# A change to a kernel

A Trainium2 kernel in raw Bass. Each change is traced through the code before it is run; then its result is given, and at the end why.

## The reference

~~~python
import numpy as np
import jax
import jax.numpy as jnp
def _softmax(x, axis=-1):
    return jax.nn.softmax(x, axis=axis)
def _gelu(x):
    return jax.nn.gelu(x, approximate=True)
def _silu(x):
    return jax.nn.silu(x)
def _sigmoid(x):
    return jax.nn.sigmoid(x)
def _layernorm(x, axis=-1, eps=1e-05):
    m = jnp.mean(x, axis=axis, keepdims=True)
    v = jnp.var(x, axis=axis, keepdims=True)
    return (x - m) / jnp.sqrt(v + eps)
def _scatter_add(tgt, idx, src, axis=0):
    return tgt.at[idx].add(src)
def _segment_sum(src, seg, n):
    return jax.ops.segment_sum(src, seg, n)
kernel_name = 'mk_adj_preln_d1_adj_r2_ccd68d'
def setup_inputs(seed: int=0):
    np.random.seed(seed)
    _w = jnp.asarray
    def _rec_inputs():
        import jax
        import jax.numpy as jnp
        _gk = jax.random.key(seed)
        x = -9.806e-05 + 1 * jax.random.normal(jax.random.fold_in(_gk, 1), (4096, 64), jnp.float32)
        _a = jax.random.bernoulli(jax.random.fold_in(_gk, 2), 0.00390625, (4096, 4096))
        _a = jnp.logical_or(_a, jnp.swapaxes(_a, -1, -2))
        _a = jnp.logical_or(_a, jnp.eye(4096, dtype=bool))
        _af = _a.astype(jnp.float32)
        adj = _af
        return (x, adj)
    x, adj = _rec_inputs()
    def _L0_gnn_setup():
        import jax, jax.numpy as jnp
        import numpy as np
        N, D_IN, D_OUT = (4096, 64, 64)
        MAX_NEIGH = 100
        DECAY = 0.5
        key = jax.random.key(seed)
        k1, k2, k3, k4 = jax.random.split(key, 4)
        stdv = 1.0 / np.sqrt(D_OUT)
        inputs = {'input': jax.random.normal(k1, (N, D_IN), dtype=jnp.float32), 'adj': jax.random.randint(k2, (N, N), 0, 2).astype(jnp.float32), 'weight': jax.random.uniform(k3, (D_IN, D_OUT), minval=-stdv, maxval=stdv, dtype=jnp.float32), 'bias': jax.random.uniform(k4, (D_OUT,), minval=-stdv, maxval=stdv, dtype=jnp.float32)}
        return inputs
    _L0_gnn_all = _L0_gnn_setup()
    _L0_gnn_in = {k: v for k, v in _L0_gnn_all.items() if k in ('weight', 'bias')}
    del _L0_gnn_all
    return {'x': x, 'adj': adj, 'L0_gnn_weight': _L0_gnn_in['weight'], 'L0_gnn_bias': _L0_gnn_in['bias']}
def reference(x, adj, L0_gnn_weight, L0_gnn_bias):
    import jax
    import jax.numpy as jnp
    def _L0_gnn_ref(input, adj, weight, bias):
        import jax, jax.numpy as jnp
        import numpy as np
        N, D_IN, D_OUT = (4096, 64, 64)
        MAX_NEIGH = 100
        DECAY = 0.5
        support = input @ weight
        mask = (adj != 0).astype(support.dtype)
        rank = jnp.cumsum(mask, axis=1)
        deg = rank[:, -1:]
        k = jnp.minimum(deg, float(MAX_NEIGH))
        pos = rank - (deg - k)
        w = mask * jnp.where(pos > 0, DECAY ** (k - pos), 0.0)
        out = w @ support + bias
        return out
    h = jnp.maximum(_layernorm(x, axis=-1), 0.0)
    x = x + _L0_gnn_ref(h, adj, L0_gnn_weight, L0_gnn_bias)
    return x
_drawn_inputs = setup_inputs
def setup_inputs(seed=0):
    import zlib
    import numpy as np
    out = dict(_drawn_inputs(seed))
    spreads = {}
    factors = {}
    for name, (base, spread) in spreads.items():
        noise = np.random.default_rng([zlib.crc32(name.encode()), seed]).standard_normal(out[name].shape)
        drawn = base * np.exp(spread * noise) if base else spread * noise
        out[name] = jnp.asarray(drawn.astype(out[name].dtype))
    for name, factor in factors.items():
        out[name] = (out[name] * factor).astype(out[name].dtype)
    return out
~~~

## The kernel

This version passes the check below.

~~~python
from contextlib import ExitStack
import concourse.bass as bass
from concourse import mybir
F32 = mybir.dt.float32
BF16 = mybir.dt.bfloat16
I16 = mybir.dt.int16
ALU = mybir.AluOpType
ACT = mybir.ActivationFunctionType
AX_X = mybir.AxisListType.X
P = 128
RT = 2
W = 124
CARRY = P - W
G3 = 3
PANEL_GROUPS = [3, 3, 3, 2]
PANELS = len(PANEL_GROUPS)
MAX_NEIGH = 100
EPS = 1e-5
EXP_BITS = 128
SHIFT = 127 - MAX_NEIGH
OFF = 8192.0
BITS0 = EXP_BITS * (MAX_NEIGH - OFF)
def gnn_layer(nc, x, adj, weight, bias, out):
    N, D = x.shape
    NT = N // P
    BI = RT * P
    NB = N // BI
    NC = (N - P) // W + 1
    NG = NC // G3
    NQ = NC - 1
    assert NQ * W + P == N and NG * G3 == NC and sum(PANEL_GROUPS) == NG and NQ % CARRY == 0 and NB % 2 == 0
    GW = G3 * W
    PW = max(PANEL_GROUPS) * GW + CARRY
    SP3 = 3 * D
    LAG = 4
    LC = NG + LAG
    LG = LC + 2
    KP = NQ // 2
    HALF = KP * W
    ST = KP + 1
    LN = [(0, KP // 2), (KP // 2, ST)]
    RUN = KP // 2
    XB = 4
    TOTALS = {3: (1, 9), 7: (9, 21)}
    group0 = [sum(PANEL_GROUPS[:q]) for q in range(PANELS)]
    panel_of = [q for q in range(PANELS) for _ in range(PANEL_GROUPS[q])]
    adj_v = adj.rearrange("(b t p) c -> b p t c", t=RT, p=P)
    out_v = out.rearrange("(b t p) d -> b p t d", t=RT, p=P)
    x_v = x.rearrange("(t p) d -> p t d", p=P)
    with ExitStack() as ctx:
        def sb(name, shape, dt):
            return ctx.enter_context(nc.sbuf_tensor(name, shape, dt))
        def psum(name, shape, dt):
            return ctx.enter_context(nc.psum_tensor(name, shape, dt))
        def sem(name):
            return ctx.enter_context(nc.semaphore(name))
        panel = sb("panel", [P, 2 * PANELS, RT, PW], F32)
        panel_hi = panel[:].rearrange("p q t c -> p (q t c)").bitcast(BF16).rearrange(
            "p (q t c h) -> p q t c h", q=2 * PANELS, t=RT, h=2)[:, :, :, :, 1]
        mask = sb("mask", [P, 2, NC, BI], BF16)
        right = sb("right", [P, 2, BI], BF16)
        wts = sb("wts", [P, NG, G3, BI], I16)
        wts_bf = wts[:].rearrange("p g k i -> p (g k i)").bitcast(BF16).rearrange(
            "p (g k i) -> p g k i", g=NG, k=G3)
        supp = sb("supp", [P, NC, 3, D], BF16)
        ident = sb("ident", [P, P], BF16)
        ident_f = sb("ident_f", [P, P], F32)
        tri = sb("tri", [P, P], BF16)
        tri_last = sb("tri_last", [P, P], BF16)
        ones = sb("ones", [P, P], BF16)
        left = sb("left", [P, 2 * NQ], BF16)
        wsb = sb("wsb", [P, 2, D], F32)
        bias_sb = sb("bias_sb", [P, D], F32)
        xs = sb("xs", [P, NT, D], F32)
        xb = sb("xb", [P, NT, D], F32)
        xr = sb("xr", [P, 2, ST, D], F32)
        xc = sb("xc", [P, 2, ST, D], F32)
        sq = sb("sq", [P, 2, ST, D], F32)
        hn = sb("hn", [P, ST, 2, D], F32)
        hT = sb("hT", [P, ST, P], F32)
        s_r = sb("s_r", [P, 2, RUN, 2, D], F32)
        stat = sb("stat", [P, 7, 2, ST], F32)
        root_of_0 = sb("root_of_0", [D, 1], F32)
        agg = sb("agg", [P, RT, SP3], F32)
        part = sb("part", [P, 2, RT, D], F32)
        res = sb("res", [P, RT, D], F32)
        ps_t = psum("ps_t", [P, 2, 1024], BF16)
        ps_c = psum("ps_c", [P, 2, 1024], F32)
        ps_o = psum("ps_o", [P, 512], F32)
        ps_r = psum("ps_r", [P, 512], F32)
        panel_in = [sem(f"panel_in{q}") for q in range(2 * PANELS)]
        xr_in = [sem(f"xr_in{g}") for g in range(2)]
        w_zero = sem("w_zero")
        x_in = [sem(f"x_in{g}") for g in range(XB)]
        w_in = sem("w_in")
        bias_in = sem("bias_in")
        consts = sem("consts")
        ln_step = sem("ln_step")
        ln_centred = sem("ln_centred")
        ln_mean = sem("ln_mean")
        ln_square = sem("ln_square")
        ln_var = sem("ln_var")
        ln_sqrt = sem("ln_sqrt")
        h_ready = sem("h_ready")
        h_turned = sem("h_turned")
        hT_ready = sem("hT_ready")
        s_product = sem("s_product")
        s_high = sem("s_high")
        s_rest = sem("s_rest")
        s_middle = sem("s_middle")
        s_ready = sem("s_ready")
        xb_ready = sem("xb_ready")
        turned = sem("turned")
        masked = sem("masked")
        totalled = sem("totalled")
        right_ready = sem("right_ready")
        right_in = sem("right_in")
        counted = sem("counted")
        weighed = sem("weighed")
        gathered = sem("gathered")
        agg_ready = sem("agg_ready")
        add_step = sem("add_step")
        res_ready = sem("res_ready")
        stored = sem("stored")
        CONSTS = 8
        FEATURES_AT = (5, 6)
        SUPPORT_AT = (8, 9, 10)
        REST_AT = (9, 11, 12)
        products = [(0, RUN), (RUN, RUN), (KP, 1)]
        def product(g):
            n = products[g][1]
            bank = ps_o[:, P:2 * P] if g == 2 else ps_c[:, g, :]
            return bank.rearrange("p (k a d) -> p k a d", a=2, d=D)[:, 0:n]
        def supp_part(g, i):
            k0, n = products[g]
            if g == 2:
                return supp[:, KP:NC:KP, i, :].rearrange("p (k a) d -> p k a d", k=1)
            return supp[:, 0:NQ, i, :].rearrange("p (a k) d -> p k a d", a=2)[:, k0:k0 + n]
        block = ctx.enter_context(nc.Block())
        @block.sync
        def _(sp):
            def load(b, q):
                slot, c0, n = b % 2 * PANELS + q, group0[q] * GW, PANEL_GROUPS[q] * GW + CARRY
                if b >= 2:
                    sp.wait_ge(turned, (b - 2) * NG + group0[q] + PANEL_GROUPS[q])
                if b == 2 and q == 0:
                    sp.wait_ge(right_in, 16)
                before = b * PANELS + q - 2
                if before >= 0:
                    sp.wait_ge(panel_in[before % (2 * PANELS)], (before // (2 * PANELS) + 1) * 16)
                sp.dma_start(panel[:, slot, :, 0:n], adj_v[b, :, :, c0:c0 + n]).then_inc(panel_in[slot], 16)
            def store(b):
                sp.wait_ge(res_ready, b + 1)
                sp.dma_start(out_v[b], res[:]).then_inc(stored, 16)
            for g in range(2):
                for a in range(2):
                    r0 = a * HALF + g * RUN * P
                    sp.dma_start(xr[:, a, g * RUN:(g + 1) * RUN, :],
                                 x[r0:r0 + RUN * P, :].rearrange("(p t) d -> p t d", p=P)).then_inc(xr_in[g], 16)
                    if g == 1:
                        r0 = (a + 1) * HALF
                        sp.dma_start(xr[:, a, KP, :], x[r0:r0 + P, :]).then_inc(xr_in[g], 16)
            for b in range(NB):
                if b % XB == 2:
                    t0, n = b // XB * NT // XB, NT // XB
                    sp.dma_start(xs[:, t0:t0 + n, :], x_v[:, t0:t0 + n, :]).then_inc(x_in[b // XB], 16)
                for q in range(PANELS):
                    load(b, q)
                    if q == 1 and b >= 4:
                        store(b - 4)
            for b in range(NB - 4, NB):
                store(b)
            sp.wait_ge(stored, 16 * NB)
        @block.gpsimd
        def _(pool):
            done = [0]
            def const(ins):
                done[0] += 1
                ins.then_inc(consts, 1)
                pool.wait_ge(consts, done[0])
            def select(dst, src, op, fill, base, step, channel):
                const(nc.gpsimd.affine_select(out=dst, in_=src, compare_op=op, fill=fill, base=base,
                                              pattern=[[step, dst.shape[1]]], channel_multiplier=channel))
            const(nc.gpsimd.memset(ones[:], 1.0))
            select(ident[:], ones[:], ALU.is_equal, 0.0, 0, -1, 1)
            select(tri_last[:], ones[:], ALU.is_gt, 0.0, 0, -1, 1)
            select(tri_last[:], tri_last[:], ALU.not_equal, -OFF, 0, -1, 1)
            select(tri[:], tri_last[:], ALU.is_gt, 0.0, W, -1, 0)
            select(left[:, 0:NQ], ones[:, 0:NQ], ALU.is_gt, 0.0, W, 0, -1)
            const(nc.gpsimd.memset(left[:, NQ:2 * NQ], 0.0))
            select(ident_f[:], ones[:], ALU.is_equal, 0.0, 0, -1, 1)
            t0, t1 = LN[1]
            pool.wait_ge(ln_mean, 1)
            nc.gpsimd.tensor_tensor(
                xc[:, :, t0:t1, :], xr[:, :, t0:t1, :],
                stat[:, 1, :, t0:t1].rearrange("p a (t e) -> p a t e", e=1).to_broadcast([P, 2, t1 - t0, D]),
                ALU.subtract).then_inc(ln_centred, 1)
            pool.dma_start(bias_sb[:], bias.partition_broadcast(P)).then_inc(bias_in, 16)
            pool.wait_ge(bias_in, 16)
            def finish(b, first):
                pool.wait_ge(agg_ready, b + 1)
                nc.gpsimd.tensor_tensor(part[:, 0], agg[:, :, 2 * D:3 * D], agg[:, :, D:2 * D],
                                        ALU.add).then_inc(add_step, 1)
                pool.wait_ge(add_step, b * 2 + 1)
                nc.gpsimd.tensor_tensor(part[:, 1], part[:, 0], agg[:, :, 0:D], ALU.add).then_inc(add_step, 1)
                pool.wait_ge(add_step, b * 2 + 2)
                if not first:
                    pool.wait_ge(stored, b * 16)
                nc.gpsimd.tensor_tensor(res[:], part[:, 1], xb[:, bass.ds(b * RT, RT), :],
                                        ALU.add).then_inc(res_ready, 1)
            for g in range(3):
                pool.wait_ge(s_middle, g + 1)
                nc.gpsimd.tensor_tensor(supp_part(g, 2), s_r[:, g % 2, 0:products[g][1]], supp_part(g, 1),
                                        ALU.subtract).then_inc(s_ready, 1)
            for g in range(XB):
                t0, n = g * NT // XB, NT // XB
                pool.wait_ge(x_in[g], 16)
                nc.gpsimd.tensor_tensor(
                    xb[:, t0:t0 + n, :], xs[:, t0:t0 + n, :],
                    bias_sb[:].rearrange("p (a d) -> p a d", a=1).to_broadcast([P, n, D]), ALU.add).then_inc(xb_ready, 1)
                pool.wait_ge(xb_ready, g + 1)
                if g == 0:
                    finish(0, True)
                with pool.Fori(g * NB // XB + (g == 0), (g + 1) * NB // XB) as b:
                    finish(b, False)
        @block.scalar
        def _(act):
            act.wait_ge(w_zero, 1)
            act.dma_start(wsb[0:D, 0, :], weight).then_inc(w_in, 16)
            act.dma_start(wsb[D:P, 1, :], weight).then_inc(w_in, 16)
            nc.scalar.activation(root_of_0[:], wsb[:, 1, 0:1][0:D], ACT.Sqrt)
            def square(g):
                t0, t1 = LN[g]
                act.wait_ge(ln_centred, g + 1)
                nc.scalar.activation(sq[:, :, t0:t1, :], xc[:, :, t0:t1, :], ACT.Square).then_inc(ln_square, 1)
            def root(g):
                t0, t1 = LN[g]
                act.wait_ge(ln_var, g + 1)
                nc.scalar.activation(stat[:, 3, :, t0:t1], stat[:, 2, :, t0:t1], ACT.Sqrt).then_inc(ln_sqrt, 1)
            def copy_h(g):
                act.wait_ge(h_turned, g + 1)
                t0 = g * RUN
                nc.scalar.copy(hT[:, t0:t0 + RUN, :].rearrange("d t p -> d (t p)").rearrange("d (p t) -> d t p", t=RUN),
                               ps_c[:, g, :].rearrange("d (t p) -> d t p", t=RUN)).then_inc(hT_ready, 1)
                if g == 1:
                    nc.scalar.copy(hT[:, KP, :], ps_o[:, 0:P]).then_inc(hT_ready, 1)
            def high(g):
                act.wait_ge(s_product, g + 1)
                nc.scalar.mul(supp_part(g, 0), product(g), 2.0 ** SHIFT).then_inc(s_high, 1)
            def middle(g):
                n = products[g][1]
                act.wait_ge(s_rest, 2 * (g + 1))
                nc.scalar.copy(supp_part(g, 1), s_r[:, g % 2, 0:n]).then_inc(s_middle, 1)
            def spread(k, par):
                act.wait_ge(right_ready, k + 1)
                act.dma_start(mask[W:P, par, 0:NQ, :], right[:, par, :]).then_inc(right_in, 16)
            square(0)
            square(1)
            root(0)
            root(1)
            copy_h(0)
            copy_h(1)
            high(0)
            high(1)
            middle(0)
            high(2)
            spread(0, 0)
            middle(1)
            middle(2)
            def weigh(k, v, first):
                act.wait_ge(counted, k * NG + v + 1)
                if not first:
                    act.wait_ge(gathered, (k - 1) * NG + v + 1)
                nc.scalar.activation(wts[:, v].rearrange("p k i -> p (k i)"), ps_c[:, (k_par[0] * NG + v) % 2, 0:G3 * BI],
                                     ACT.Relu, bias=BITS0, scale=-float(EXP_BITS)).then_inc(weighed, 1)
            k_par = [0]
            def steps(k, par, n):
                for v in range(NG):
                    if v == 1 and n >= 2:
                        spread(k - 1, 1 - par)
                    j = v - LC % NG
                    back = 1 + (j < 0)
                    if n >= back:
                        k_par[0] = (par + back) % 2
                        weigh(k - back, j % NG, n == back)
            steps(0, 0, 0)
            steps(1, 1, 1)
            steps(2, 0, 2)
            steps(3, 1, 3)
            with act.Fori(2, NB // 2) as m:
                steps(m * 2, 0, 3)
                steps(m * 2 + 1, 1, 3)
            spread(NB - 1, 1)
            for j in range(NG - LC % NG, NG):
                k_par[0] = 0
                weigh(NB - 2, j, False)
            for j in range(NG):
                k_par[0] = 1
                weigh(NB - 1, j, False)
        @block.vector
        def _(dve):
            done = [0]
            def link(ins):
                done[0] += 1
                ins.then_inc(ln_step, 1)
                dve.wait_ge(ln_step, done[0])
            def stage1(k, par, v, n):
                dve.wait_ge(turned, k * NG + v + 1)
                if n >= 2:
                    dve.wait_ge(counted, (k - 2) * NG + v + 1)
                nc.vector.tensor_scalar(mask[:, par, G3 * v:G3 * v + G3, :].rearrange("p k i -> p (k i)"),
                                        ps_t[:, (par * NG + v) % 2, 0:G3 * BI], 0.0, None,
                                        ALU.not_equal).then_inc(masked, 1)
            def take_right(k, par, n):
                dve.wait_ge(totalled, k + 1)
                if n >= 2:
                    dve.wait_ge(right_in, (k - 1) * 16)
                nc.vector.tensor_copy(right[:, par, :], ps_r[:, 0:BI]).then_inc(right_ready, 1)
            def collect(k, n):
                dve.wait_ge(gathered, (k + 1) * NG)
                if n >= 1:
                    dve.wait_ge(add_step, k * 2)
                nc.vector.tensor_copy(agg[:].rearrange("p t d -> p (t d)"), ps_o[:, 0:RT * SP3]).then_inc(agg_ready, 1)
            def rest_after(step):
                for g in range(3):
                    if REST_AT[g] == step:
                        rest(g)
            def steps(k, par, n):
                for v in range(NG):
                    if v == LG % NG and n >= 2:
                        collect(k - 2, n - 2)
                    stage1(k, par, v, n)
                    if v == 0 and n >= 1:
                        take_right(k - 1, 1 - par, n - 1)
                    if n == 1:
                        rest_after(NG + v)
            def rows(a, g):
                return a[:, :, LN[g][0]:LN[g][1], :]
            def col(i, g):
                return stat[:, i, :, LN[g][0]:LN[g][1]]
            def wide(i, g):
                t0, t1 = LN[g]
                return col(i, g).rearrange("p a (t e) -> p a t e", e=1).to_broadcast([P, 2, t1 - t0, D])
            def centre(g):
                dve.wait_ge(xr_in[g], 32 * (g + 1))
                link(nc.vector.tensor_reduce(col(0, g), rows(xr, g), AX_X, ALU.add))
                mean = nc.vector.tensor_scalar(col(1, g), col(0, g), 1.0 / D, None, ALU.mult)
                if g == 1:
                    mean.then_inc(ln_mean, 1)
                else:
                    link(mean)
                    nc.vector.tensor_tensor(rows(xc, g), rows(xr, g), wide(1, g), ALU.subtract).then_inc(ln_centred, 1)
            def variance(g):
                dve.wait_ge(ln_square, g + 1)
                link(nc.vector.tensor_reduce(col(5, g), rows(sq, g), AX_X, ALU.add))
                nc.vector.tensor_scalar(col(2, g), col(5, g), 1.0 / D, EPS, ALU.mult, ALU.add).then_inc(ln_var, 1)
            def normalise(g):
                dve.wait_ge(ln_sqrt, g + 1)
                link(nc.vector.reciprocal(col(4, g), col(3, g)))
                link(nc.vector.tensor_tensor(col(0, g), col(4, g), col(4, g), ALU.mult))
                link(nc.vector.tensor_tensor(col(5, g), col(0, g), col(2, g), ALU.mult))
                link(nc.vector.tensor_scalar(col(0, g), col(5, g), -0.5, 1.5, ALU.mult, ALU.add))
                link(nc.vector.tensor_tensor(col(6, g), col(0, g), col(4, g), ALU.mult))
                for a in range(2):
                    nc.vector.scalar_tensor_tensor(
                        out=hn[:, LN[g][0]:LN[g][1], a, :], in0=rows(xc, g)[:, a], scalar=0.0, in1=wide(6, g)[:, a],
                        op0=ALU.max, op1=ALU.mult).then_inc(h_ready, 1)
            def rest(g):
                n = products[g][1]
                dve.wait_ge(s_high, g + 1)
                if g == 2:
                    dve.wait_ge(s_ready, 1)
                for a in range(2):
                    nc.vector.scalar_tensor_tensor(out=s_r[:, g % 2, 0:n, a], in0=product(g)[:, :, a],
                                                   scalar=2.0 ** SHIFT, in1=supp_part(g, 0)[:, :, a], op0=ALU.mult,
                                                   op1=ALU.subtract).then_inc(s_rest, 1)
            nc.vector.memset(wsb[:], 0.0).then_inc(w_zero, 1)
            centre(0)
            centre(1)
            variance(0)
            stage1(0, 0, 0, 0)
            normalise(0)
            variance(1)
            stage1(0, 0, 1, 0)
            normalise(1)
            for v in range(2, NG):
                stage1(0, 0, v, 0)
                rest_after(v)
            steps(1, 1, 1)
            steps(2, 0, 2)
            steps(3, 1, 3)
            with dve.Fori(2, NB // 2) as m:
                steps(m * 2, 0, 4)
                steps(m * 2 + 1, 1, 4)
            take_right(NB - 1, 1, 3)
            collect(NB - 2, 3)
            collect(NB - 1, 3)
        @block.tensor
        def _(pe):
            def turn(k, par, v, n):
                q = panel_of[v]
                slot = par * PANELS + q
                if v == group0[q]:
                    pe.wait_ge(panel_in[slot], (k // 2 + 1) * 16 if isinstance(k, int) else (k_half[0] + 1) * 16)
                if n >= 1 or v >= 2:
                    pe.wait_ge(masked, k * NG + v - 1)
                for i in range(G3):
                    c = (v - group0[q]) * G3 + i
                    for t in range(RT):
                        ins = nc.tensor.transpose(ps_t[:, (par * NG + v) % 2, (i * RT + t) * P:(i * RT + t + 1) * P],
                                                  panel_hi[:, slot, t, c * W:c * W + P], ident[:])
                ins.then_inc(turned, 1)
            def totals(k, par, c0, c1, n):
                pe.wait_ge(masked, k * NG + (c1 - 1) // G3 + 1)
                if c0 == 1 and n >= 1:
                    pe.wait_ge(right_ready, k)
                for c in range(c0, c1):
                    r = c % CARRY * NQ
                    ones_left = ones[:, 0:NQ] if c == NQ else left[:, NQ - c:2 * NQ - c]
                    ins = nc.tensor.matmul(ps_r[r:r + NQ, 0:BI], ones_left, mask[:, par, c, :],
                                           start=(c <= CARRY), stop=(c > NQ - CARRY))
                if c1 == NC:
                    ins.then_inc(totalled, 1)
            def count(k, par, v):
                if v == 0:
                    pe.wait_ge(right_in, (k + 1) * 16)
                if not (isinstance(k, int) and k == 0 and v < 2):
                    pe.wait_ge(weighed, k * NG + v - 1)
                if isinstance(k, int) and k == 0 and v == 0:
                    pe.wait_ge(s_rest, 6)
                c, out_c = G3 * v, ps_c[:, (par * NG + v) % 2, :]
                flat = mask[:, par, c:c + G3, :].rearrange("p k i -> p (k i)")
                nc.tensor.matmul(out_c[:, 0:2 * BI], tri[:], flat[:, 0:2 * BI], start=True, stop=True)
                nc.tensor.matmul(out_c[:, 2 * BI:3 * BI], tri_last[:] if v == NG - 1 else tri[:],
                                 flat[:, 2 * BI:3 * BI], start=True, stop=True).then_inc(counted, 1)
            def gather(k, par, v, n):
                pe.wait_ge(weighed, k * NG + v + 1)
                if v == 0 and n >= 1:
                    pe.wait_ge(agg_ready, k)
                if n == 0 and k == 0:
                    pe.wait_ge(s_ready, 1 if G3 * (v + 1) <= RUN else 3)
                for i in range(G3):
                    c = G3 * v + i
                    for t in range(RT):
                        ins = nc.tensor.matmul(ps_o[:, t * SP3:(t + 1) * SP3], wts_bf[:, v, i, t * P:(t + 1) * P],
                                               supp[:, c, :, :].rearrange("p k d -> p (k d)"),
                                               start=(c == 0 and t == 0), stop=(c == NC - 1),
                                               skip_group_check=True)
                ins.then_inc(gathered, 1)
            k_half = [0]
            def stage2(k, par, n, v):
                for lag, what in ((LC, "count"), (LG, "gather")):
                    j = v - lag % NG
                    back = lag // NG + (j < 0)
                    if n < back:
                        continue
                    if what == "count":
                        count(k - back, (par + back) % 2, j % NG)
                    else:
                        gather(k - back, (par + back) % 2, j % NG, n - back)
            def features(g):
                pe.wait_ge(h_ready, 2 * (g + 1))
                for t in range(RUN):
                    ins = nc.tensor.transpose(ps_c[:, g, t * P:(t + 1) * P],
                                              hn[:, g * RUN + t, :, :].rearrange("p a d -> p (a d)"), ident_f[:])
                if g == 1:
                    ins = nc.tensor.transpose(ps_o[:, 0:P], hn[:, KP, :, :].rearrange("p a d -> p (a d)"), ident_f[:])
                ins.then_inc(h_turned, 1)
            def support(g):
                k0, n = products[g]
                pe.wait_ge(hT_ready, min(2 * g + 1, 3))
                if g == 0:
                    pe.wait_ge(w_in, 32)
                flat = hT[:].rearrange("d t p -> d (t p)")
                for i in range(n):
                    r = KP * P if g == 2 else (k0 + i) * W
                    ins = nc.tensor.matmul(product(g)[:, i].rearrange("p a d -> p (a d)"), flat[:, r:r + P],
                                           wsb[:].rearrange("p a d -> p (a d)"), start=True, stop=True)
                ins.then_inc(s_product, 1)
            def steps(k, par, n):
                for v in range(NG):
                    turn(k, par, v, n)
                    if n <= 1:
                        prologue(n * NG + v)
                    if v == 0 and n >= 1:
                        totals(k - 1, 1 - par, 21, NC, n - 1)
                    if v in TOTALS:
                        totals(k, par, *TOTALS[v], n)
                    stage2(k, par, n, v)
            def prologue(step):
                for g in range(2):
                    if FEATURES_AT[g] == step:
                        features(g)
                for g in range(3):
                    if SUPPORT_AT[g] == step:
                        support(g)
            pe.wait_ge(consts, CONSTS)
            steps(0, 0, 0)
            steps(1, 1, 1)
            steps(2, 0, 2)
            steps(3, 1, 3)
            with pe.Fori(2, NB // 2) as m:
                k_half[0] = m
                steps(m * 2, 0, 4)
                steps(m * 2 + 1, 1, 4)
            totals(NB - 1, 1, 21, NC, 3)
            for v in range(LG):
                if v < LC:
                    j = v - LC % NG
                    count(NB - 1 - (j < 0), 1 - (j < 0), j % NG)
                j = v - LG % NG
                gather(NB - 1 - (j < 0), 1 - (j < 0), j % NG, 3)
_INS = ["x", "adj", "L0_gnn_weight", "L0_gnn_bias"]
def kernel(**inputs):
    import numpy as _np
    import concourse.bacc as _bacc
    from concourse import mybir as _mybir
    from concourse.bass_utils import run_bass_kernel_spmd as _run
    nc = _bacc.Bacc("TRN2", target_bir_lowering=False, num_devices=1)
    arrays, args = {}, []
    for name in _INS:
        a = _np.ascontiguousarray(inputs[name])
        arrays[f"in_{name}_dram"] = a
        args.append(nc.dram_tensor(f"in_{name}_dram", a.shape, _mybir.dt.from_np(a.dtype), kind="ExternalInput").ap())
    shape = arrays["in_x_dram"].shape
    args.append(nc.dram_tensor("out_0_dram", shape, _mybir.dt.float32, kind="ExternalOutput").ap())
    gnn_layer(nc, *args)
    r = _run(nc, [arrays], core_ids=[0])
    return r.results[0]["out_0_dram"]
~~~

## The check

Each version is built for the chip and then run in the instruction-level simulator with its race detector on. The run must end, and the outputs must be finite and agree with the reference within bounds. A version can fail by a data race, a semaphore race, a deadlock, NaN or inf, wrong values, a read of memory that it has not written, or a refusal by the build. The simulator fills memory that was never written with NaN and refuses most reads of bytes that still belong to an earlier tile.

## Change 1, to the kernel above

~~~diff
--- before.py
+++ after.py
@@ -38,8 +38,8 @@
     KP = NQ // 2
     HALF = KP * W
     ST = KP + 1
-    LN = [(0, KP // 2), (KP // 2, ST)]
     RUN = KP // 2
+    HW = RUN * P
     XB = 4
     TOTALS = {3: (1, 9), 7: (9, 21)}
     group0 = [sum(PANEL_GROUPS[:q]) for q in range(PANELS)]
@@ -73,13 +73,14 @@
         bias_sb = sb("bias_sb", [P, D], F32)
         xs = sb("xs", [P, NT, D], F32)
         xb = sb("xb", [P, NT, D], F32)
-        xr = sb("xr", [P, 2, ST, D], F32)
-        xc = sb("xc", [P, 2, ST, D], F32)
-        sq = sb("sq", [P, 2, ST, D], F32)
-        hn = sb("hn", [P, ST, 2, D], F32)
-        hT = sb("hT", [P, ST, P], F32)
-        s_r = sb("s_r", [P, 2, RUN, 2, D], F32)
-        stat = sb("stat", [P, 7, 2, ST], F32)
+        xr = sb("xr", [P, ST, 2, D], F32)
+        xT = sb("xT", [P, ST * P], F32)
+        hT = sb("hT", [P, ST * P], F32)
+        sqT = sb("sqT", [P, ST * P], F32)
+        s_r = sb("s_r", [P, 3, RUN, 2, D], F32)
+        stat = sb("stat", [P, 6, 2 * ST], F32)
+        centre = sb("centre", [P, P], F32)
+        average = sb("average", [P, 2], F32)
         root_of_0 = sb("root_of_0", [D, 1], F32)
         agg = sb("agg", [P, RT, SP3], F32)
         part = sb("part", [P, 2, RT, D], F32)
@@ -96,15 +97,15 @@
         bias_in = sem("bias_in")
         consts = sem("consts")
         ln_step = sem("ln_step")
-        ln_centred = sem("ln_centred")
-        ln_mean = sem("ln_mean")
-        ln_square = sem("ln_square")
+        x_turned = sem("x_turned")
+        xT_ready = sem("xT_ready")
+        x_centred = sem("x_centred")
+        h_ready = sem("h_ready")
+        squared = sem("squared")
         ln_var = sem("ln_var")
         ln_sqrt = sem("ln_sqrt")
-        h_ready = sem("h_ready")
-        h_turned = sem("h_turned")
-        hT_ready = sem("hT_ready")
         s_product = sem("s_product")
+        s_scaled = sem("s_scaled")
         s_high = sem("s_high")
         s_rest = sem("s_rest")
         s_middle = sem("s_middle")
@@ -122,15 +123,21 @@
         add_step = sem("add_step")
         res_ready = sem("res_ready")
         stored = sem("stored")
-        CONSTS = 8
-        FEATURES_AT = (5, 6)
-        SUPPORT_AT = (8, 9, 10)
-        REST_AT = (9, 11, 12)
+        CONSTS_X = 9
+        CONSTS = 15
+        SUPPORT_AT = (0, 1, 1)
+        SCALE_AT = 3
+        REST_AT = (5, 6, 7)
         products = [(0, RUN), (RUN, RUN), (KP, 1)]
         def product(g):
             n = products[g][1]
-            bank = ps_o[:, P:2 * P] if g == 2 else ps_c[:, g, :]
+            bank = ps_o[:, 2 * P:3 * P] if g == 2 else ps_c[:, g, :]
             return bank.rearrange("p (k a d) -> p k a d", a=2, d=D)[:, 0:n]
+        def part_of(a, g):
+            return a[:, g * HW:(g + 1) * HW] if g < 2 else a[:, KP * P:ST * P]
+        def centred(g):
+            return ps_c[:, g, :] if g < 2 else ps_o[:, P:2 * P]
+        variances = ps_o[:, 3 * P:3 * P + 2 * ST]
         def supp_part(g, i):
             k0, n = products[g]
             if g == 2:
@@ -155,11 +162,11 @@
             for g in range(2):
                 for a in range(2):
                     r0 = a * HALF + g * RUN * P
-                    sp.dma_start(xr[:, a, g * RUN:(g + 1) * RUN, :],
+                    sp.dma_start(xr[:, g * RUN:(g + 1) * RUN, a, :],
                                  x[r0:r0 + RUN * P, :].rearrange("(p t) d -> p t d", p=P)).then_inc(xr_in[g], 16)
                     if g == 1:
                         r0 = (a + 1) * HALF
-                        sp.dma_start(xr[:, a, KP, :], x[r0:r0 + P, :]).then_inc(xr_in[g], 16)
+                        sp.dma_start(xr[:, KP, a, :], x[r0:r0 + P, :]).then_inc(xr_in[g], 16)
             for b in range(NB):
                 if b % XB == 2:
                     t0, n = b // XB * NT // XB, NT // XB
@@ -182,19 +189,19 @@
                 const(nc.gpsimd.affine_select(out=dst, in_=src, compare_op=op, fill=fill, base=base,
                                               pattern=[[step, dst.shape[1]]], channel_multiplier=channel))
             const(nc.gpsimd.memset(ones[:], 1.0))
+            select(ident_f[:], ones[:], ALU.is_equal, 0.0, 0, -1, 1)
+            const(nc.gpsimd.memset(centre[:], 0.0))
+            const(nc.gpsimd.memset(average[:], 0.0))
+            for a in range(2):
+                const(nc.gpsimd.memset(centre[a * D:(a + 1) * D, a * D:(a + 1) * D], -1.0 / D))
+                const(nc.gpsimd.memset(average[a * D:(a + 1) * D, a:a + 1], 1.0 / D))
+            select(centre[:], centre[:], ALU.not_equal, 1.0 - 1.0 / D, 0, -1, 1)
             select(ident[:], ones[:], ALU.is_equal, 0.0, 0, -1, 1)
             select(tri_last[:], ones[:], ALU.is_gt, 0.0, 0, -1, 1)
             select(tri_last[:], tri_last[:], ALU.not_equal, -OFF, 0, -1, 1)
             select(tri[:], tri_last[:], ALU.is_gt, 0.0, W, -1, 0)
             select(left[:, 0:NQ], ones[:, 0:NQ], ALU.is_gt, 0.0, W, 0, -1)
             const(nc.gpsimd.memset(left[:, NQ:2 * NQ], 0.0))
-            select(ident_f[:], ones[:], ALU.is_equal, 0.0, 0, -1, 1)
-            t0, t1 = LN[1]
-            pool.wait_ge(ln_mean, 1)
-            nc.gpsimd.tensor_tensor(
-                xc[:, :, t0:t1, :], xr[:, :, t0:t1, :],
-                stat[:, 1, :, t0:t1].rearrange("p a (t e) -> p a t e", e=1).to_broadcast([P, 2, t1 - t0, D]),
-                ALU.subtract).then_inc(ln_centred, 1)
             pool.dma_start(bias_sb[:], bias.partition_broadcast(P)).then_inc(bias_in, 16)
             pool.wait_ge(bias_in, 16)
             def finish(b, first):
@@ -210,7 +217,7 @@
                                         ALU.add).then_inc(res_ready, 1)
             for g in range(3):
                 pool.wait_ge(s_middle, g + 1)
-                nc.gpsimd.tensor_tensor(supp_part(g, 2), s_r[:, g % 2, 0:products[g][1]], supp_part(g, 1),
+                nc.gpsimd.tensor_tensor(supp_part(g, 2), s_r[:, g, 0:products[g][1]], supp_part(g, 1),
                                         ALU.subtract).then_inc(s_ready, 1)
             for g in range(XB):
                 t0, n = g * NT // XB, NT // XB
@@ -229,43 +236,40 @@
             act.dma_start(wsb[0:D, 0, :], weight).then_inc(w_in, 16)
             act.dma_start(wsb[D:P, 1, :], weight).then_inc(w_in, 16)
             nc.scalar.activation(root_of_0[:], wsb[:, 1, 0:1][0:D], ACT.Sqrt)
+            def copy_x(g):
+                act.wait_ge(x_turned, g + 1)
+                nc.scalar.copy(part_of(xT, g).rearrange("d (p t) -> d t p", t=RUN),
+                               ps_c[:, g, :].rearrange("d (t p) -> d t p", t=RUN)).then_inc(xT_ready, 1)
+                if g == 1:
+                    nc.scalar.copy(part_of(xT, 2), ps_o[:, 0:P]).then_inc(xT_ready, 1)
             def square(g):
-                t0, t1 = LN[g]
-                act.wait_ge(ln_centred, g + 1)
-                nc.scalar.activation(sq[:, :, t0:t1, :], xc[:, :, t0:t1, :], ACT.Square).then_inc(ln_square, 1)
-            def root(g):
-                t0, t1 = LN[g]
-                act.wait_ge(ln_var, g + 1)
-                nc.scalar.activation(stat[:, 3, :, t0:t1], stat[:, 2, :, t0:t1], ACT.Sqrt).then_inc(ln_sqrt, 1)
-            def copy_h(g):
-                act.wait_ge(h_turned, g + 1)
-                t0 = g * RUN
-                nc.scalar.copy(hT[:, t0:t0 + RUN, :].rearrange("d t p -> d (t p)").rearrange("d (p t) -> d t p", t=RUN),
-                               ps_c[:, g, :].rearrange("d (t p) -> d t p", t=RUN)).then_inc(hT_ready, 1)
-                if g == 1:
-                    nc.scalar.copy(hT[:, KP, :], ps_o[:, 0:P]).then_inc(hT_ready, 1)
+                act.wait_ge(x_centred, g + 1)
+                nc.scalar.activation(part_of(sqT, g), centred(g), ACT.Square).then_inc(squared, 1)
+            def root():
+                act.wait_ge(ln_var, 1)
+                nc.scalar.activation(stat[:, 1, :], stat[:, 0, :], ACT.Sqrt).then_inc(ln_sqrt, 1)
             def high(g):
-                act.wait_ge(s_product, g + 1)
-                nc.scalar.mul(supp_part(g, 0), product(g), 2.0 ** SHIFT).then_inc(s_high, 1)
+                n = products[g][1]
+                act.wait_ge(s_scaled, g + 1)
+                nc.scalar.copy(supp_part(g, 0), s_r[:, g, 0:n]).then_inc(s_high, 1)
             def middle(g):
                 n = products[g][1]
-                act.wait_ge(s_rest, 2 * (g + 1))
-                nc.scalar.copy(supp_part(g, 1), s_r[:, g % 2, 0:n]).then_inc(s_middle, 1)
+                act.wait_ge(s_rest, g + 1)
+                nc.scalar.copy(supp_part(g, 1), s_r[:, g, 0:n]).then_inc(s_middle, 1)
             def spread(k, par):
                 act.wait_ge(right_ready, k + 1)
                 act.dma_start(mask[W:P, par, 0:NQ, :], right[:, par, :]).then_inc(right_in, 16)
-            square(0)
-            square(1)
-            root(0)
-            root(1)
-            copy_h(0)
-            copy_h(1)
+            copy_x(0)
+            copy_x(1)
+            for g in range(3):
+                square(g)
+            root()
             high(0)
             high(1)
             middle(0)
             high(2)
+            middle(1)
             spread(0, 0)
-            middle(1)
             middle(2)
             def weigh(k, v, first):
                 act.wait_ge(counted, k * NG + v + 1)
@@ -334,57 +338,45 @@
                         take_right(k - 1, 1 - par, n - 1)
                     if n == 1:
                         rest_after(NG + v)
-            def rows(a, g):
-                return a[:, :, LN[g][0]:LN[g][1], :]
-            def col(i, g):
-                return stat[:, i, :, LN[g][0]:LN[g][1]]
-            def wide(i, g):
-                t0, t1 = LN[g]
-                return col(i, g).rearrange("p a (t e) -> p a t e", e=1).to_broadcast([P, 2, t1 - t0, D])
-            def centre(g):
-                dve.wait_ge(xr_in[g], 32 * (g + 1))
-                link(nc.vector.tensor_reduce(col(0, g), rows(xr, g), AX_X, ALU.add))
-                mean = nc.vector.tensor_scalar(col(1, g), col(0, g), 1.0 / D, None, ALU.mult)
-                if g == 1:
-                    mean.then_inc(ln_mean, 1)
-                else:
-                    link(mean)
-                    nc.vector.tensor_tensor(rows(xc, g), rows(xr, g), wide(1, g), ALU.subtract).then_inc(ln_centred, 1)
-            def variance(g):
-                dve.wait_ge(ln_square, g + 1)
-                link(nc.vector.tensor_reduce(col(5, g), rows(sq, g), AX_X, ALU.add))
-                nc.vector.tensor_scalar(col(2, g), col(5, g), 1.0 / D, EPS, ALU.mult, ALU.add).then_inc(ln_var, 1)
-            def normalise(g):
-                dve.wait_ge(ln_sqrt, g + 1)
-                link(nc.vector.reciprocal(col(4, g), col(3, g)))
-                link(nc.vector.tensor_tensor(col(0, g), col(4, g), col(4, g), ALU.mult))
-                link(nc.vector.tensor_tensor(col(5, g), col(0, g), col(2, g), ALU.mult))
-                link(nc.vector.tensor_scalar(col(0, g), col(5, g), -0.5, 1.5, ALU.mult, ALU.add))
-                link(nc.vector.tensor_tensor(col(6, g), col(0, g), col(4, g), ALU.mult))
-                for a in range(2):
-                    nc.vector.scalar_tensor_tensor(
-                        out=hn[:, LN[g][0]:LN[g][1], a, :], in0=rows(xc, g)[:, a], scalar=0.0, in1=wide(6, g)[:, a],
-                        op0=ALU.max, op1=ALU.mult).then_inc(h_ready, 1)
+            def rectify(g):
+                dve.wait_ge(x_centred, g + 1)
+                nc.vector.tensor_scalar(part_of(hT, g), centred(g), 0.0, None, ALU.max).then_inc(h_ready, 1)
+            def scale_rows():
+                dve.wait_ge(s_product, 3)
+                nc.vector.tensor_scalar(stat[:, 0, :], variances, 1.0, EPS, ALU.mult, ALU.add).then_inc(ln_var, 1)
+                dve.wait_ge(ln_sqrt, 1)
+                link(nc.vector.reciprocal(stat[:, 2, :], stat[:, 1, :]))
+                link(nc.vector.tensor_tensor(stat[:, 3, :], stat[:, 2, :], stat[:, 2, :], ALU.mult))
+                link(nc.vector.tensor_tensor(stat[:, 4, :], stat[:, 3, :], stat[:, 0, :], ALU.mult))
+                link(nc.vector.tensor_scalar(stat[:, 3, :], stat[:, 4, :], -0.5 * 2.0 ** SHIFT, 1.5 * 2.0 ** SHIFT,
+                                             ALU.mult, ALU.add))
+                link(nc.vector.tensor_tensor(stat[:, 5, :], stat[:, 3, :], stat[:, 2, :], ALU.mult))
+            def scale(g):
+                k0, n = products[g]
+                nc.vector.tensor_tensor(
+                    s_r[:, g, 0:n].rearrange("p k a d -> p (k a) d"), product(g).rearrange("p k a d -> p (k a) d"),
+                    stat[:, 5, 2 * k0:2 * (k0 + n)].rearrange("p (k e) -> p k e", e=1).to_broadcast([P, 2 * n, D]),
+                    ALU.mult).then_inc(s_scaled, 1)
             def rest(g):
                 n = products[g][1]
                 dve.wait_ge(s_high, g + 1)
-                if g == 2:
-                    dve.wait_ge(s_ready, 1)
-                for a in range(2):
-                    nc.vector.scalar_tensor_tensor(out=s_r[:, g % 2, 0:n, a], in0=product(g)[:, :, a],
-                                                   scalar=2.0 ** SHIFT, in1=supp_part(g, 0)[:, :, a], op0=ALU.mult,
-                                                   op1=ALU.subtract).then_inc(s_rest, 1)
+                if g < 2:
+                    parts = [(s_r[:, g, 0:n, a], supp_part(g, 0)[:, :, a]) for a in range(2)]
+                else:
+                    parts = [(s_r[:, g, 0:n], supp_part(g, 0))]
+                for whole, top in parts:
+                    ins = nc.vector.tensor_tensor(whole, whole, top, ALU.subtract)
+                ins.then_inc(s_rest, 1)
             nc.vector.memset(wsb[:], 0.0).then_inc(w_zero, 1)
-            centre(0)
-            centre(1)
-            variance(0)
-            stage1(0, 0, 0, 0)
-            normalise(0)
-            variance(1)
-            stage1(0, 0, 1, 0)
-            normalise(1)
-            for v in range(2, NG):
+            rectify(0)
+            rectify(1)
+            rectify(2)
+            for v in range(NG):
                 stage1(0, 0, v, 0)
+                if v == SCALE_AT:
+                    scale_rows()
+                    for g in range(3):
+                        scale(g)
                 rest_after(v)
             steps(1, 1, 1)
             steps(2, 0, 2)
@@ -427,7 +419,7 @@
                 if not (isinstance(k, int) and k == 0 and v < 2):
                     pe.wait_ge(weighed, k * NG + v - 1)
                 if isinstance(k, int) and k == 0 and v == 0:
-                    pe.wait_ge(s_rest, 6)
+                    pe.wait_ge(s_scaled, 3)
                 c, out_c = G3 * v, ps_c[:, (par * NG + v) % 2, :]
                 flat = mask[:, par, c:c + G3, :].rearrange("p k i -> p (k i)")
                 nc.tensor.matmul(out_c[:, 0:2 * BI], tri[:], flat[:, 0:2 * BI], start=True, stop=True)
@@ -458,24 +450,32 @@
                         count(k - back, (par + back) % 2, j % NG)
                     else:
                         gather(k - back, (par + back) % 2, j % NG, n - back)
-            def features(g):
-                pe.wait_ge(h_ready, 2 * (g + 1))
+            def turn_x(g):
+                pe.wait_ge(xr_in[g], 32 * (g + 1))
                 for t in range(RUN):
-                    ins = nc.tensor.transpose(ps_c[:, g, t * P:(t + 1) * P],
-                                              hn[:, g * RUN + t, :, :].rearrange("p a d -> p (a d)"), ident_f[:])
+                    ins = nc.tensor.transpose(ps_c[:, g, t * P:(t + 1) * P], xr[:, g * RUN + t, :, :].rearrange("p a d -> p (a d)"), ident_f[:])
                 if g == 1:
-                    ins = nc.tensor.transpose(ps_o[:, 0:P], hn[:, KP, :, :].rearrange("p a d -> p (a d)"), ident_f[:])
-                ins.then_inc(h_turned, 1)
+                    ins = nc.tensor.transpose(ps_o[:, 0:P], xr[:, KP, :, :].rearrange("p a d -> p (a d)"), ident_f[:])
+                ins.then_inc(x_turned, 1)
+            def centre_x(g):
+                pe.wait_ge(xT_ready, g + 1)
+                whole, n = part_of(xT, g), min(512, part_of(xT, g).shape[1])
+                for i in range(whole.shape[1] // n):
+                    ins = nc.tensor.matmul(centred(g)[:, i * n:(i + 1) * n], centre[:], whole[:, i * n:(i + 1) * n],
+                                           start=True, stop=True)
+                ins.then_inc(x_centred, 1)
             def support(g):
                 k0, n = products[g]
-                pe.wait_ge(hT_ready, min(2 * g + 1, 3))
+                pe.wait_ge(h_ready, (1, 2, 3)[g])
+                pe.wait_ge(squared, (1, 2, 3)[g])
                 if g == 0:
                     pe.wait_ge(w_in, 32)
-                flat = hT[:].rearrange("d t p -> d (t p)")
                 for i in range(n):
                     r = KP * P if g == 2 else (k0 + i) * W
-                    ins = nc.tensor.matmul(product(g)[:, i].rearrange("p a d -> p (a d)"), flat[:, r:r + P],
-                                           wsb[:].rearrange("p a d -> p (a d)"), start=True, stop=True)
+                    nc.tensor.matmul(product(g)[:, i].rearrange("p a d -> p (a d)"), hT[:, r:r + P],
+                                     wsb[:].rearrange("p a d -> p (a d)"), start=True, stop=True)
+                    ins = nc.tensor.matmul(variances[:, 2 * (k0 + i):2 * (k0 + i + 1)], sqT[:, r:r + P], average[:],
+                                           start=True, stop=True)
                 ins.then_inc(s_product, 1)
             def steps(k, par, n):
                 for v in range(NG):
@@ -488,12 +488,14 @@
                         totals(k, par, *TOTALS[v], n)
                     stage2(k, par, n, v)
             def prologue(step):
-                for g in range(2):
-                    if FEATURES_AT[g] == step:
-                        features(g)
                 for g in range(3):
                     if SUPPORT_AT[g] == step:
                         support(g)
+            pe.wait_ge(consts, CONSTS_X)
+            turn_x(0)
+            turn_x(1)
+            for g in range(3):
+                centre_x(g)
             pe.wait_ge(consts, CONSTS)
             steps(0, 0, 0)
             steps(1, 1, 1)
~~~

### Trace

1. Diff in order.
- `LN` goes and `HW = RUN * P` = 1024 comes.
- Buffers: `xr` becomes [P, 17, 2, 64]. `xc`, `sq` and `hn` go. `xT`, `hT` and `sqT` are [P, 2176] F32. `s_r` gets 3 slots, `stat` is [P, 6, 34], and `centre` and `average` are new.
- Semaphores: six go (`ln_centred`, `ln_mean`, `ln_square`, `h_turned`, `hT_ready`, old `h_ready`) and six come, a redefined `h_ready` among them.
- Constants: `CONSTS_X`, `CONSTS`, and new steps.
- `ps_o`: `product(2)` moves to columns 256:384, `centred(2)` takes 128:256, `variances` takes 384:418.
- sync: destinations in `xr`.
- gpsimd: constant order, removed subtraction, `s_r` slot.
- scalar: `copy_x`, `square`, one `root`, `high` from `s_r`, `spread` later.
- vector: `rectify`, `scale_rows`, `scale`, new `rest`.
- tensor: `turn_x`, `centre_x`, `support` with variance matmuls, `count` on `s_scaled`.

2. Space. Five buffers of 8704 bytes become four, `s_r` grows by 4096, and `centre` plus `average` take 520. Old sum 52,664 bytes, new sum 48,440. It shrinks.

3. Are the constants counted correctly? `ones` 1, `ident_f` 2, two memsets 4, the loop over `a` 8, the select on `centre` 9. Then `ident` 10, `tri_last` 11 and 12, `tri` 13, `left` 14 and 15. `pe.wait_ge(consts, CONSTS_X)` with 9 and then 15 are right. The diagonal blocks hold -1/64, and the diagonal gets 1 - 1/64.

4. Loads and transposes. For g=0 two DMAs give 32, for g=1 four give 64, matching `32 * (g + 1)`. `xr[p, 8g+t, a]` holds row 1984a + 1024g + 8p + t. The transpose puts (a d) on partitions, and `copy_x` stores column 1024g + 8p + t. Slot 16 holds rows 1984 and 3968 onward, in `xT` columns 2048:2176. The last ordinary chunk, k=15, reads columns 1860:1988, all written. Every byte of `xT`, `hT` and `sqT` has a writer.

5. PSUM reuse by bytes. `centre_x(0)` waits `xT_ready` 1, (1) waits 2, (2) waits 3. Each comes after the copy of the columns it overwrites or reads. Matmuls are 512 columns, one bank, and 128 for g=2. `support(g)` waits `h_ready` and `squared` at g+1, so both readers of `ps_c[:, g]` are done before `product(g)` overwrites it.

6. Values. Sum of squares of centred data over 64 gives the variance. Chunk k writes columns 2k and 2k+1 of `variances`, k=0..16, all 34 columns. `scale_rows` waits `s_product` 3. The Newton factor carries 2^27, and `stat[:, 5]` is sliced 0:16, 16:32, 32:34. `max` before a positive row scale equals `max` after it. `supp_part(g, 0)` is the rounded `s_r`, the next part the rounded remainder. The arithmetic agrees with the reference.

7. Same-engine hazards on VectorE. Each read of a fresh `stat` column follows a `link`, which waits. `scale` follows the last link. `rest` writes `s_r` in place after `s_high`. For g<2 two subtractions share one increment, on the second. Can `middle` pass before the first is finished? The Trainium skill on PSUM calls this engine's queue strict FIFO. The pair has no mutual dependency, and the increment sits on the later instruction. This looks ordered, with some reliance on completion following queue order.

8. Deadlock? PE finishes `centre_x`, then step 0 with `support(0)`, step 1 with the other two; these need only `rectify` and `square`, which precede everything on their queues. DVE at v=3 waits `s_product` 3, then `ln_sqrt`; ACT reaches `root()` after the squares. `rest` at v=5, 6, 7 waits `s_high` 1, 2, 3. ACT runs high 0, high 1, middle 0 (needs `s_rest` 1), high 2, middle 1, then `spread(0, 0)`. `right_ready` 1 comes in `steps(1, 1, 1)`, after every `rest`. No cycle.

9. Does `count` still protect the banks? `count(0)` waits `s_scaled` 3, after all reads of `product` and `variances`. `rest`, `high` and `middle` now read `s_r`, so `gather` may overwrite `ps_o`.

10. Bank of `variances`. `ps_o` is [P, 512] F32, 2048 bytes: one bank. It holds `centred(2)` at 128:256 and `variances` at 384:418. `support(0)` waits `h_ready` 1, `squared` 1 and `w_in`, and then writes `variances[:, 0:2]` and onward to column 16. Readers of `centred(2)` are `rectify(2)`, which raises `h_ready` to 3, and `square(2)`, which raises `squared` to 3. Is either ordered before those writes? `x_centred` 3 orders only their start after `centre_x(2)`. After `squared` 1, ACT still has `square(1)` and `square(2)` to run. Nothing in `support(0)` waits for them; `support(1)` waits only for 2. Hence TensorE can write the bank while ScalarE reads it, on all four quadrants. The columns are disjoint, but the Trainium skill on PSUM says any access by two engines to one bank and quadrant at once collides, whatever the address.

11. A second pair: `square(g)` on ScalarE and `rectify(g)` on VectorE both wait only `x_centred` at g+1 and read the same `centred(g)`. No semaphore separates them. The same page counts read against read as a collision and reports wrong data from it. In the old code `rest(g)` read `product(g)` only after `s_high`, so that order does not exist here.

12. Weighing. Bytes, counts, values and space all close. The unordered bank accesses do not: `support(0)` and `support(1)` into `ps_o` against `square(2)` and `rectify(2)`, and the two readers of `centred(g)`. Whether they overlap depends on timing, and a detector that works only by bytes would see nothing, so a pass stays possible. The forecast is a PSUM bank conflict, first between the two readers of `centred(g)` or the `variances` write in `ps_o`.

Verdict before the run: it fails with a data race (chance of passing: 42 in 100).

### Result

The version failed with a data race.

~~~text
PsumBankConflict: PSUM bank conflict (core 0): Activation READ(ps_c) and the earlier DVE READ(ps_c) both use PSUM bank 2, partitions 0-31, and nothing orders them: the earlier instruction is DVE instruction #2 and engine Activation is only synchronized with DVE instructions through #1.
Prior Instruction I-785 : DVE TensorScalarPtr wait:S[x_centred]>=1 out=[dt.float32@hT_set:[[2176, 128], [1, 1024]]] in=[dt.float32@ps_c_set:[[2048, 128], [1, 1024]], 0] op0=AluOpType.max reverse0=False op1=AluOpType.bypass reverse1=False apply_transpose=False is_tensor_scalar_addr=False is_scalar_tensor_tensor=False is_tensor_tensor_scan=False negate_second_output=False  update:S[h_ready]++1
Current Instruction I-472 : ACT Activation wait:S[x_centred]>=1 out=[dt.float32@sqT_set:[[2176, 128], [1, 1024]]] in=[dt.float32@ps_c_set:[[2048, 128], [1, 1024]], 0, 1, 0] func=ActivationFunctionType.Square  update:S[squared]++1
~~~

## Trying a fix

Steps 11 and 10 found it. Bank 2 is `centred(0)`: I-785 is `rectify(0)`, I-472 is `square(0)`, both waiting only for `x_centred` 1. This repair is to order each pair of readers, and hold `support(0)` until both readers of `centred(2)` finish.

~~~diff
--- before.py
+++ after.py
@@ -244,5 +244,5 @@
                     nc.scalar.copy(part_of(xT, 2), ps_o[:, 0:P]).then_inc(xT_ready, 1)
             def square(g):
-                act.wait_ge(x_centred, g + 1)
+                act.wait_ge(h_ready, g + 1)
                 nc.scalar.activation(part_of(sqT, g), centred(g), ACT.Square).then_inc(squared, 1)
             def root():
@@ -467,6 +467,6 @@
             def support(g):
                 k0, n = products[g]
-                pe.wait_ge(h_ready, (1, 2, 3)[g])
-                pe.wait_ge(squared, (1, 2, 3)[g])
+                pe.wait_ge(h_ready, 3)
+                pe.wait_ge(squared, 3)
                 if g == 0:
                     pe.wait_ge(w_in, 32)
~~~

`h_ready` g+1 follows `rectify(g)`, which follows `x_centred`, so ScalarE reads each bank after VectorE. Full counts of 3 keep the `variances` writes off the `ps_o` bank until its readers end. No cycle appears: the three `rectify` calls lead VectorE's queue and need only `centre_x`. The remaining risk is a fault hidden so far, such as the shared `s_rest` increment or rounding; neither looks wrong in the code. Chance of passing: 88 in 100.

The patched version failed with a data race.

~~~text
RaceCondition: Single-core race (core 0)
WRITE(supp) without proper synchronization with prior op READ(supp) which is Pool instruction #22, but this WRITE is only synchronized with Pool instructions through #20.
Prior Instruction I-317 :  PL TensorTensor wait:S[s_middle]>=1 out=[dt.bfloat16@supp_set+128:[[6336, 128], [192, 8], [3072, 2], [1, 64]]] in=[dt.float32@s_r_set:[[3072, 128], [1, 1024]], dt.bfloat16@supp_set+64:[[6336, 128], [192, 8], [3072, 2], [1, 64]]] op=AluOpType.subtract  update:S[s_ready]++1
Current Instruction I-492 : ACT TensorCopy wait:S[s_rest]>=3 out=[dt.bfloat16@supp_set+3136:[[6336, 128], [3072, 2], [1, 64]]] in=[dt.float32@s_r_set+2048:[[3072, 128], [1, 128]]]  update:S[s_middle]++1
~~~

### A second try, on top of the first

The first fault is gone: the message names no bank, and another fault it hid now shows. With `NQ` 32 and `KP` 16, `supp_part(0, i)` covers chunks 0 to 7 and 16 to 23, while `supp_part(2, i)` covers chunks 16 and 32. Both contain chunk 16. I-317 is GpSimd's first subtraction and reads part 1 of chunk 16; I-492 is `middle(2)` and rewrites it at offset 3136 = 16 * 192 + 64. ScalarE waits only for `s_rest` 3. Change 1 dropped `dve.wait_ge(s_ready, 1)` from `rest(2)`, which had ordered the two through VectorE. The new `s_r` slot removed only the buffer's reason for that wait. The repair waits for `s_ready` 1 in `middle(2)`, at the write that needs it.

~~~diff
--- before.py
+++ after.py
@@ -256,4 +256,6 @@
                 n = products[g][1]
                 act.wait_ge(s_rest, g + 1)
+                if g == 2:
+                    act.wait_ge(s_ready, 1)
                 nc.scalar.copy(supp_part(g, 1), s_r[:, g, 0:n]).then_inc(s_middle, 1)
             def spread(k, par):
~~~

`s_ready` 1 is raised by I-317 itself, so `middle(2)` writes after that read. It depends on `middle(0)`, earlier on ScalarE's queue, so no cycle arises. GpSimd's third subtraction waits `s_middle` 3 and so also follows its first, which writes part 2 of chunk 16. `high(2)` already follows `rest(0)` through `middle(0)`. A later fault in `count` or `gather` remains possible, though their waits look complete. Chance of passing: 90 in 100.

The patched version passed the check.

The run confirms the three added orders together; the patched version was not run on a chip. The wait in `middle(2)` is all that differs between the last two runs, so they show its effect alone; no run tested the first try's two hunks apart. The patch cures both faults and gives up some overlap: `square(g)` now follows `rectify(g)`, and `support(0)` waits for all three groups. `pe.wait_ge(h_ready, 3)` is redundant, since `squared` 3 implies it. The first forecast's "the three `rectify` calls lead VectorE's queue" is false: the `wsb` memset precedes them.

## Why change 1 failed

Two rules decide the case. The first is in the Trainium skill's PSUM page: two engines in one bank and quadrant must be ordered, reads against reads included. Before the change, ScalarE squared `xc` in SBUF and VectorE read `xc` there too, so those reads touched no PSUM bank; `s_high` ordered the two engines' reads of `product(g)`, which were in PSUM.

The second is by bytes: a write must follow an earlier read of the same bytes on another engine, even when both belong to different groups of the code. `dve.wait_ge(s_ready, 1)` ordered this before the change.

A run on a chip can go wrong when the PSUM accesses overlap: that page measured a ScalarE read against a VectorE read raising `PSUM_COLLISION` and returning wrong data. This kernel was not run on a chip.

The trace in hindsight. The forecast was right. Step 11 decided it and names the reported pair. Step 10's `ps_o` conflict is also real by the code, though no run reported it; the patched version lacks both.

Step 8 is false in "which precede everything on their queues": `copy_x(0)` and `copy_x(1)` precede `square`, the `wsb` memset precedes `rectify`, and `support(0)` also needs `w_in` 32. No cycle follows.

Step 12 is false in "Bytes, counts, values and space all close". The first try's run showed the unordered read and write of chunk 16 in `supp`. No step of the trace checked that read.

The result settles step 12's doubt: for two engines in PSUM the checker works by bank and quadrant.

To carry over. When a change gives one PSUM result two readers on different engines, or places a new output in a bank still being read, check that a semaphore orders each cross-engine pair by bank and quadrant, reads against reads included. When it drops a wait because a buffer is no longer reused, check which other bytes that wait protected.
